# A change to a kernel

A Trainium2 kernel in Tile. Each change is traced through the code before it is run; then its result is given, and at the end why.

## The inputs

From the reference program:

~~~python
kernel_name = 'mk_cond_resid_d1_seqx_r2_26c2ff'
_drawn_inputs = setup_inputs
def setup_inputs(seed: int=0):
    np.random.seed(seed)
    _w = jnp.asarray
    def _rec_inputs():
        import jax
        import jax.numpy as jnp
        _rk = jax.random.key(seed)
        x = -0.000125 + 0.9999 * jax.random.normal(jax.random.fold_in(_rk, 1), (32, 512, 512), jnp.float32)
        _lenS = 512 - jax.random.randint(jax.random.fold_in(_rk, 7), (32,), 0, max(1, 512 // 4) + 1, jnp.int32)
        _lenS2 = 512 - jax.random.randint(jax.random.fold_in(_rk, 8), (32,), 0, max(1, 512 // 4) + 1, jnp.int32)
        cond_1024 = -0.00493535 + 1.00056 * jax.random.normal(jax.random.fold_in(_rk, 11), (32, 512), jnp.float32)
        return (x, cond_1024)
    x, cond_1024 = _rec_inputs()
    def _L0_cond_setup():
        import jax, jax.numpy as jnp
        import numpy as np
        import math
        N, T, D, H = (64, 256, 512, 512)
        def lstm_forward(x, h0, Wx, Wh, b):
            Hd = h0.shape[1]
            xW = jnp.einsum('ntd,dg->ntg', x, Wx) + b
            c0 = jnp.zeros_like(h0)
            def step(carry, xw_t):
                prev_h, prev_c = carry
                a = xw_t + prev_h @ Wh
                i = jax.nn.sigmoid(a[:, :Hd])
                f = jax.nn.sigmoid(a[:, Hd:2 * Hd])
                o = jax.nn.sigmoid(a[:, 2 * Hd:3 * Hd])
                g = jnp.tanh(a[:, 3 * Hd:])
                next_c = f * prev_c + i * g
                next_h = o * jnp.tanh(next_c)
                return ((next_h, next_c), next_h)
            (_, _), hs = jax.lax.scan(step, (h0, c0), jnp.swapaxes(xW, 0, 1))
            return jnp.swapaxes(hs, 0, 1)
        key = jax.random.key(seed)
        k1, k2, k3, k4 = jax.random.split(key, 4)
        x = jax.random.normal(k1, (N, T, D), dtype=jnp.float32)
        h0 = jax.random.normal(k2, (N, H), dtype=jnp.float32)
        Wx = jax.random.normal(k3, (D, 4 * H), dtype=jnp.float32) / math.sqrt(D)
        Wh = jax.random.normal(k4, (H, 4 * H), dtype=jnp.float32) / math.sqrt(H)
        b = jnp.zeros((4 * H,), dtype=jnp.float32)
        return {'x': x, 'h0': h0, 'Wx': Wx, 'Wh': Wh, 'b': b}
    _L0_cond_all = _L0_cond_setup()
    _L0_cond_in = {k: v for k, v in _L0_cond_all.items() if k in ('Wx', 'Wh', 'b')}
    del _L0_cond_all
    return {'x': x, 'cond_1024': cond_1024, 'L0_cond_Wx': _L0_cond_in['Wx'], 'L0_cond_Wh': _L0_cond_in['Wh'], 'L0_cond_b': _L0_cond_in['b']}
def setup_inputs(seed=0):
    import zlib
    import numpy as np
    out = dict(_drawn_inputs(seed))
    spreads = {'L0_cond_b': (0.0, 0.1)}
    factors = {}
    for name, (base, spread) in spreads.items():
        noise = np.random.default_rng([zlib.crc32(name.encode()), seed]).standard_normal(out[name].shape)
        drawn = base * np.exp(spread * noise) if base else spread * noise
        out[name] = jnp.asarray(drawn.astype(out[name].dtype))
    for name, factor in factors.items():
        out[name] = (out[name] * factor).astype(out[name].dtype)
    return out
~~~

## The kernel

This version passes the check below. Parts that the changes do not touch are left out, as marked.

~~~python
from bisect import insort
from contextlib import ExitStack
from itertools import count as count_from
import concourse.bass as bass
import concourse.tile as tile
from concourse import mybir
from concourse._compat import with_exitstack
F32 = mybir.dt.float32
AF = mybir.ActivationFunctionType
PSUM = bass.MemoryType.PSUM
DRAM = bass.MemoryType.DRAM
P = 128
B = 32
T = 512
NJ = 4
G = 4
IFG = 3 * P
ROW = 8
NROWS = T // ROW
C = 256
MO = 4
A_OPS = [('add', 2, 3), ('add', 1, 8), ('add', 0, 9), ('add', 6, 7), ('sub', 11, 0), ('sub', 6, 4), ('sub', 13, 2), ('sub', 12, 1), ('add', 1, 3), ('add', 13, 16), ('add', 5, 8), ('add', 3, 5), ('add', 4, 18), ('sub', 6, 0), ('sub', 4, 11), ('add', 5, 22), ('add', 19, 21), ('sub', 7, 19)]
A_OF = [0, 8, 0, 1, 9, 10, 11, 1, 12, 14, 15, 17, 16, 5, 13, 18, 2, 19, 20, 4, 21, 22, 23, 24, 25, 7]
B_OF = [[(2, 1), (3, 1)], [(6, 1)], [(3, 1), (0, -1)], [(4, 1), (6, 1)], [(0, 1), (6, 1)], [(0, 1)], [(1, 1), (3, 1)], [(4, 1), (7, -1)], [(1, 1), (3, 1), (4, 1), (6, 1), (5, -1), (7, -1)], [(3, 1), (0, -1)], [(4, 1), (6, 1), (5, -1), (7, -1)], [(0, 1), (7, -1)], [(4, 1), (0, -1)], [(5, 1)], [(3, 1), (7, -1)], [(1, 1), (6, 1), (2, -1)], [(2, 1), (6, -1)], [(1, 1), (6, 1), (2, -1), (5, -1)], [(2, 1), (1, -1)], [(1, 1)], [(0, 1), (2, 1), (5, 1), (7, 1), (1, -1), (3, -1), (4, -1), (6, -1)], [(1, 1), (3, 1), (7, -1)], [(7, 1)], [(1, 1), (4, 1), (6, 1), (2, -1), (5, -1), (7, -1)], [(4, 1), (7, -1)], [(5, 1), (7, 1), (1, -1), (3, -1)]]
C_OPS = [('sub', 4, 1), ('sub', 26, 3), ('sub', 26, 5), ('sub', 2, 28), ('sub', 3, 28), ('sub', 0, 29), ('sub', 29, 7), ('sub', 6, 32), ('add', 3, 32), ('sub', 33, 8), ('add', 8, 0), ('sub', 9, 27), ('add', 35, 10), ('sub', 11, 7), ('add', 37, 39), ('add', 27, 12), ('add', 39, 12), ('sub', 14, 40), ('sub', 13, 15), ('sub', 1, 15), ('sub', 16, 44), ('add', 1, 16), ('sub', 46, 17), ('sub', 45, 18), ('add', 13, 19), ('sub', 19, 49), ('sub', 20, 2), ('sub', 52, 42), ('sub', 21, 19), ('add', 6, 54), ('add', 14, 55), ('add', 14, 54), ('add', 53, 22), ('add', 55, 22), ('sub', 23, 17), ('add', 56, 60), ('add', 58, 61), ('add', 24, 61), ('add', 52, 63), ('sub', 63, 36), ('sub', 25, 57), ('sub', 25, 65)]
C_OF = [30, 38, 31, 34, 41, 48, 47, 43, 62, 50, 51, 59, 64, 66, 67, 56]
R = len(A_OF)
PAIR_A_OPS = [('add', 0, 1), ('add', 2, 3), ('add', 0, 3), ('sub', 1, 3), ('sub', 2, 0), ('sub', 5, 0), ('sub', 1, 9)]
PAIR_A_OF = [4, 5, 0, 1, 0, 3, 6, 7, 8, 8, 9, 3, 5, 10]
PAIR_B = [22, 5, 19, 13, 14, 12, 11, 24, 2, 16, 26, 17, 18, 1]
PAIR_C_OPS = [('add', 2, 3), ('add', 0, 4), ('add', 1, 4), ('add', 1, 5), ('add', 0, 5), ('add', 18, 6), ('sub', 16, 6), ('add', 19, 7), ('add', 20, 8), ('add', 2, 10), ('add', 23, 9), ('sub', 24, 11), ('add', 23, 12), ('add', 24, 12), ('add', 26, 13)]
PAIR_C_OF = [21, 14, 28, 15, 17, 25, 27, 22]
B_OF.append([(1, 1), (6, 1), (2, -1)])
PER = ROW * MO
HEAD = 6 * ROW
TAIL = 2 * ROW
NSB = (T - HEAD - TAIL) // PER
END = HEAD + NSB * PER
assert END + TAIL == T
LEAD = 25
NODES = 10
FIXED = 160
ROOM = 4300
FIRST_SUMS = 1200
BETWEEN = 1300
HEAD_ROOM = 5000
FILL_ROOM = 3000
HALF_ROOM = 2000
SPACING = 5
LATE_ORDER = (1, 0, 2, 3, (0, (0, 1)), (0, (2, 3)))
COPIED = (23, 24, 25)
SLACK = [2, 2, 2, 8]
PAIR_SLACK = [2, 6]
AHEAD = 5
RAW_FIRST = 4
def rows_by_use():
    found = []
    def visit(v):
        if v < 2 * MO:
            found.append(v // 2)
        else:
            visit(A_OPS[v - 2 * MO][1])
            visit(A_OPS[v - 2 * MO][2])
    for v in A_OF:
        visit(v)
    return list(dict.fromkeys(found))
ROWS_AT = rows_by_use()
PAIR_ROW = 2
UNITS = (
    [(0, 0), (1, 0)]
    + [(0, j) for j in range(1, NJ)]
    + [(1, j) for j in range(1, NJ)]
    + [(i, j) for i in range(2, PAIR_ROW) for j in range(NJ)]
)
EARLY = 2
RESIDENT = (0, 1, 5)
B_AT = [B_OF.index(b) for b in B_OF]
B_OPS = [
# ... lines 79 to 111 left out
    -26,
    (3, "add", 4, 6),
    -4,
    (4, "add", 0, 6),
    -5,
    (0, "add", 2, 3),
    -1,
]
def check_sums():
    value = {b: {b: 1} for b in range(8)}
    for op in B_OPS:
        if isinstance(op, int):
            continue
        n, how, a, b = op
        total = dict(value[a])
        for block, sign in value[b].items():
            total[block] = total.get(block, 0) + (sign if how == "add" else -sign)
        value[8 + n] = {block: sign for block, sign in total.items() if sign}
    for n, terms in enumerate(B_OF):
        assert len(terms) == 1 or value[8 + B_AT[n]] == dict(terms)
check_sums()
PAIR_AT = len(UNITS)
PAIRS = len(PAIR_A_OF)
SECOND_AT = PAIR_AT + PAIRS
OFF = 16
START_STEP = HEAD - LEAD
START = START_STEP + OFF
UNIT_AT = list(range(len(UNITS)))
def second_begin(n):
    return n + n * (START - SECOND_AT - PAIRS) // PAIRS
def begin(n):
    half, at = divmod(n, R // 2)
    return PER // 2 * half + at + (at >= 5) + (at >= 9)
def streamed(n):
    return len(B_OF[n]) > 1 or B_OF[n][0][0] not in RESIDENT
LAST = START + PER * (NSB - 1) + begin(R - 1)
HALVES = LAST + 3 - OFF
LOAD_AT = (2, 14, 15)
EARLY_SUMS = (
    (12, 2, 5, None, "sub", 4, 0),
    (16, 4, 6, 0, "sub", 2, 6),
    (7, 5, 6.5, 2, "sub", 4, 7),
    (2, 5, 7, 3, "sub", 3, 0),
    (15, 6, 7.5, 1, "sub", 1, 8),
    (17, 7, 8.5, 3, "sub", 9, 5),
    (18, 7, 9, 2, "sub", 2, 1),
    (14, 8, 9.5, None, "sub", 3, 7),
    (11, 8, 10, None, "sub", 0, 7),
)
LATE_SUMS = (
    (0, 16, 18, "add", 2, 3, True),
    (4, 19, 20, "add", 0, 6, True),
    (3, 22, 23, "add", 4, 6, True),
    (10, 25, 26, "sub", 8, 5, False),
    (10, 25, 27, "sub", 8, 7, True),
    (8, 29, 30, "add", 8, 1, False),
    (8, 29, 31, "add", 8, 3, True),
    (6, 33, 34, "add", 1, 3, True),
    (21, 36, 37, "sub", 8, 7, True),
    (25, 39, 40, "sub", 5, 8, True),
    (23, 44, 45, "sub", 8, 2, False),
    (23, 44, 46, "add", 8, 1, True),
    (20, 48, 49, "sub", 0, 8, False),
    (20, 48, 50, "sub", 8, 3, True),
)
RELOADS = ((42, 10),)
SINGLES = ((23, 22, 7), (24, 1, 6))
RELEASES = ((26, 4), (27, 6), (40, 7), (51, 2), (51, 3))
ROWS_IN = (0, 1, 2, 10)
DIRECT = (14, 12, 11)
EARLY_SINGLES = (1, 22)
XW_AT = 11
LATE_ROW = END // ROW
LATE_END = END + ROW + 4
LATE_AT = [LAST + 2 + SPACING * u for u in range(NJ + 2)]
LATE_PLAN = (
    ((1, 0), (1, 1), (5, 0)),
    ((5, 1), (6, 0), (6, 1)),
    ((7, 0), (7, 1)),
    ((2, 0), (2, 1), (3, 0)),
    ((3, 1), (4, 0), (4, 1)),
)
FILL_FROM, FILL_TO = LAST + 4, T - 3 + OFF
class Scheme:
    def __init__(self, mo, a_ops, a_of, b_of, c_ops, c_of, begin, late5, copied, slack):
        self.mo, self.a_ops, self.a_of, self.b_of, self.c_ops, self.c_of = mo, a_ops, a_of, b_of, c_ops, c_of
        self.begin, self.late5 = begin, late5
        r = self.r = len(a_of)
        self.node_uses = [a_of.count(v) for v in range(2 * mo + len(a_ops))]
        for _, a, b in a_ops:
            self.node_uses[a] += 1
            self.node_uses[b] += 1
        ready = list(range(r))
        for _, a, b in c_ops:
            ready.append(max(ready[a], ready[b]))
        self.by_ready = {n: [r + i for i in range(len(c_ops)) if ready[r + i] == n] for n in range(r)}
        uses = self.uses = [0] * len(ready)
        self.copied = set()
        for i, (_, a, b) in enumerate(c_ops):
            n = ready[r + i]
            uses[a] += 1
            uses[b] += 1
            for v, other in ((a, b), (b, a)):
                if v < r and (v != n or other == v or n in copied):
                    self.copied.add(v)
        for v in c_of:
            uses[v] += 1
            if v < r:
                self.copied.add(v)
        users = {v: [r + i for i, (_, a, b) in enumerate(c_ops) if v in (a, b)] for v in range(len(ready))}
        at_half = self.at_half = set()
        for v in range(len(ready) - 1, r - 1, -1):
            n = ready[v]
            if (n in c_ops[v - r][1:] and n not in copied) or any(ready[u] == n and u in at_half for u in users[v]):
                at_half.add(v)
        def done_at(n):
            return begin(n) + 4
        limit = self.limit = {}
        for v in range(len(ready) - 1, r - 1, -1):
            n = ready[v]
            limit[v] = min(
                [limit[u] if u not in at_half else done_at(ready[u]) for u in users[v]]
                + [done_at(n) + 1 + slack[at // NJ] for at, u in enumerate(c_of) if u == v]
            )
            if v not in at_half and limit[v] < done_at(n) + 2:
                at_half.add(v)
class Run:
    def __init__(self, scheme, at, row):
        self.scheme, self.at, self.row = scheme, at, row
CYCLE = Scheme(
    MO, A_OPS, A_OF, list(range(R)), C_OPS, C_OF, begin, lambda n: n % (R // 2) in (4, 8, 12), COPIED, SLACK
)
FIRST_PAIR, SECOND_PAIR = (
    Scheme(2, PAIR_A_OPS, PAIR_A_OF, PAIR_B, PAIR_C_OPS, PAIR_C_OF, begin, lambda n: False, (), slack)
    for begin, slack in ((lambda n: n, [2, 2]), (second_begin, PAIR_SLACK))
)
RUNS = [Run(FIRST_PAIR, PAIR_AT, PAIR_ROW), Run(SECOND_PAIR, SECOND_AT, PAIR_ROW + 2)] + [
    Run(CYCLE, START + PER * sb, HEAD // ROW + MO * sb) for sb in range(NSB)
]
AT_FIRST = ((4, (4,)), (3, (2, 3)), (2, (7,)), (0, (1,)), (1, (6,)), (0, (5,)))
IN_STEPS = ((4, (4,)), (2, (7,)), (0, (1,)), (1, (6,)), (0, (5,)), (1, (5,)), (3, (2, 3)))
# ... lines 253 to 264 left out
):
    nc = tc.nc
    const = ctx.enter_context(tc.tile_pool(name="const", bufs=1))
    xpool = ctx.enter_context(tc.tile_pool(name="xpool", bufs=7))
    spool = ctx.enter_context(tc.tile_pool(name="spool", bufs=4))
    rpool = ctx.enter_context(tc.tile_pool(name="rpool", bufs=1))
    upool = ctx.enter_context(tc.tile_pool(name="upool", bufs=1))
    opool = ctx.enter_context(tc.tile_pool(name="opool", bufs=2))
    work = ctx.enter_context(tc.tile_pool(name="work", bufs=1))
    dram = ctx.enter_context(tc.tile_pool(name="dram", bufs=1, space=DRAM))
    psum = ctx.enter_context(tc.tile_pool(name="psum", bufs=1, space=PSUM))
    gates = [psum.tile([P, G * P], F32, name=f"gates_{i}") for i in range(2)]
    accs = [psum.tile([P, 2, C], F32, name=f"acc_{i}") for i in range(2)]
    p5 = psum.tile([P, 2, C], F32, name="p5")
    pps = [psum.tile([P, 2, C], F32, name=f"pp_{i}") for i in range(3)]
    bias_t = const.tile([P, G * NJ], F32, name="bias_t")
    bias_sb = const.tile([P, G * P], F32, name="bias_sb")
    h_init = const.tile([P, NJ, B], F32, name="h_init")
    wh_sb = const.tile([P, NJ, NJ, 2 * C], F32, name="wh_sb")
    raw_sb = const.tile([P, 8, 4, C], F32, name="raw_sb")
    raw = [raw_sb[:, i] for i in range(8)]
    tt_sb = const.tile([P, 8, 4, C], F32, name="tt_sb")
    tt_ = [tt_sb[:, i] for i in range(8)]
    rows, xw, stored = {}, {}, {}
    def load_row(i, a=0, b=ROW, queue=nc.sync):
        if i not in rows:
            rows[i] = xpool.tile([P, ROW, NJ, B], F32, name=f"row_{i}", tag="row")
        queue.dma_start(
            out=rows[i][:, a:b].rearrange("p t q b -> p (t q b)"),
            in_=x[i][:, a * P : b * P],
        )
    xr = {}
    def load_residual(t):
        m = xr[t] = xr[t + 1] = opool.tile([P, 2, NJ, B], F32, name=f"xr_{t}", tag="xr")
        i, a = divmod(t, ROW)
        nc.sync.dma_start(
            out=m.rearrange("p t q b -> p (t q b)"),
            in_=x[i][:, a * P : (a + 2) * P],
        )
    load_row(0, 0, 4, nc.scalar)
    load_row(0, 4, 8, nc.scalar)
    c_init = work.tile([P, P], F32, name="c_init", tag="c", bufs=2)
# ... lines 307 to 321 left out
    def t_pair(j):
        w, t = raw_sb[:, j::NJ], tt_sb[:, j::NJ]
        return [
            lambda: nc.vector.tensor_sub(t[:, :, 0::3], w[:, :, 1::2], w[:, :, 0:2]),
            lambda: nc.vector.tensor_sub(t[:, :, 1], w[:, :, 3], t[:, :, 0]),
            lambda: nc.vector.tensor_sub(t[:, :, 2], w[:, :, 2], t[:, :, 1]),
        ]
    def t_sums(i):
        w, t = raw[i], tt_[i]
        return [
            lambda: nc.vector.tensor_sub(t[:, 0::3], w[:, 1::2], w[:, 0:2]),
            lambda: nc.vector.tensor_sub(t[:, 1], w[:, 3], t[:, 0]),
            lambda: nc.vector.tensor_sub(t[:, 2], w[:, 2], t[:, 1]),
        ]
    def raw_factor(i, s):
        return raw[i][:, {1: 0, 2: 2, 3: 3}[s]] if s in (1, 2, 3) else tt_[i][:, {4: 2, 5: 0, 6: 1, 7: 3}[s]]
    PLACE = {1: (0, 0), 5: (0, 1), 6: (0, 2), 4: (1, 0), 7: (1, 1), 2: (1, 2), 3: (1, 3)}
    kept = {
        n: (
            dram.tile([P, 3 * C], F32, name=f"keep_a_{n}"),
            dram.tile([P, 4 * C], F32, name=f"keep_b_{n}"),
        )
        for n in range(len(B_OF))
        if streamed(n) and B_AT[n] == n
    }
    def keep(n, parts):
        a, b = kept[n]
        if len(parts) == 2:
            nc.sync.dma_start(out=a, in_=parts[0].rearrange("p n c -> p (n c)"))
            nc.sync.dma_start(out=b, in_=parts[1].rearrange("p n c -> p (n c)"))
            return
        a, b = (t.rearrange("p (n c) -> p n c", c=C) for t in kept[n])
        for to, part in zip((a[:, 0:1], a[:, 1:3], b[:, 0:2], b[:, 2:4]), parts):
            nc.sync.dma_start(out=to, in_=part)
    def parts_of(i):
        return raw[i][:, 0:1], tt_[i][:, 0:2], tt_[i][:, 2:4], raw[i][:, 2:4]
    def ring(n, name):
        return (
            rpool.tile([P, 3, C], F32, name=f"wa_{name}", tag="wa", bufs=3),
            rpool.tile([P, 4, C], F32, name=f"wb_{name}", tag="wb", bufs=4),
        )
    def views(t):
        a, b = t
        return (a[:, 0:1], a[:, 1:3]) + ((b[:, 0:2], b[:, 2:4]) if b is not None else ())
    def sources(u):
        return parts_of(u) if isinstance(u, int) else u if len(u) == 4 else views(u)
    def combine(engine, to, how, a, b, parts):
        for part in parts:
            fn = engine.tensor_add if how == "add" else engine.tensor_sub
            fn(sources(to)[part], sources(a)[part], sources(b)[part])
    state = {}
    A_PART, B_PART, WHOLE = (0, 1), (2, 3), (0, 1, 2, 3)
    scratch = []
    def scratch_tile(i):
        return xpool.tile([P, ROW, NJ, B], F32, name=f"scratch_{i}", tag="row").rearrange("p t q b -> p (t q b)")
    def scratch_set(a, b):
        return a.rearrange("p (n c) -> p n c", c=C)[:, 0:3], b.rearrange("p (n c) -> p n c", c=C)
    late, stored_sums = [], set()
    def keep_now(n, t):
        keep(n, sources(t) if isinstance(t, int) else t)
        stored_sums.update((n, half) for half in range(2))
    def make(n, at, by, to, how, a, b, keeps=True):
        done = []
        def part(k):
            t = to()
            combine(nc.vector, t, how, a() if callable(a) else a, b() if callable(b) else b, (k,))
            done.append(k)
            if keeps and len(t) == 4:
                dst = kept[n][k // 2].rearrange("p (n c) -> p n c", c=C)
                nc.sync.dma_start(out=dst[:, ((0, 1), (1, 3), (0, 2), (2, 4))[k][0] : ((0, 1), (1, 3), (0, 2), (2, 4))[k][1]], in_=t[k])
            elif keeps and k % 2:
                nc.sync.dma_start(out=kept[n][k // 2], in_=t[k // 2].rearrange("p n c -> p (n c)"))
            if keeps and k % 2:
                stored_sums.add((n, k // 2))
        for k in range(4):
            push(
                by + k / 8,
                (1 if k == 0 else 2) * C,
                lambda k=k: part(k),
                lambda _, k=k: state["window"] >= at and len(done) == k,
            )
    def in_ring(n):
        job = jobs[PAIR_AT + PAIR_B.index(n)]
        def to():
            if not hasattr(job, "ring"):
                job.ring = ring(None, f"make_{n}")
            return job.ring
        return to
    S = [lambda i=i: scratch[i] for i in range(5)]
    def reload(n, t):
        for to, k in zip(t, kept[n]):
            nc.sync.dma_start(out=to.rearrange("p n c -> p (n c)"), in_=k)
    def head(v):
        state["window"] = v
        if v == 2:
            tiles = []
            for i in range(2):
                k = PAIR_ROW + 1 + i
                rows[k] = xpool.tile([P, ROW, NJ, B], F32, name=f"row_{k}", tag="row")
                tiles.append(scratch_tile(i))
            unit_free.append(rows[PAIR_ROW + 2].rearrange("p (h t) q b -> p h (t q b)", h=2))
            scratch.extend(ring(None, name) for name in ("early_0", "early_1"))
            in_ring(12)()
            extra.append(tiles[0].rearrange("p (h c) -> p h c", h=2))
            scratch.append(scratch_set(tiles[1], tiles[0]))
            spread = [upool.tile([P, 2, C], F32, name=f"early_{i}", tag="xw", bufs=4) for i in range(4)]
            scratch.append((spread[0][:, 0:1], *spread[1:]))
            late.append(tiles[1])
            for args in EARLY_SUMS:
                n, at, by, to, how, a, b = args
                make(n, at, by, S[to] if isinstance(to, int) else in_ring(n), how, *(u if u < 8 else S[u - 8] for u in (a, b)))
        if v == PAIR_AT + 4:
            pair_free.extend(
                spool.tile([P, 2, 2 * C], F32, name=f"slot_h{i}", tag="sums", bufs=2) for i in range(2)
            )
        if v == PAIR_AT + 5:
            pair_free.extend(t for t in unit_free if any(t is u for u in spare + pair_slots))
            pair_free.append(extra[0])
        if v == OFF:
            scratch.append(scratch_set(late[0], scratch_tile(2)))
            for n, at, by, how, a, b, keeps in LATE_SUMS:
                make(n, at, by, S[4], how, *(u if u < 8 else S[4] for u in (a, b)), keeps)
        for at, n in RELOADS:
            if v == at:
                reload(n, scratch[4])
        for at, n, i in SINGLES:
            if v == at:
                keep_now(n, i)
        for at, i in RELEASES:
            if v == at:
                free.extend(as_slot(t[i]) for t in (raw, tt_))
        if v == SECOND_AT + 8:
            assert len(pair_free) == 6
            pair_free[:] = [t for t in pair_free if t is not extra[0]]
            for t in pair_free:
                if any(t is u for u in pair_slots):
                    node_free.extend(pair[:, e] for pair, u in zip(node_pairs[3:], pair_slots) if u is t for e in range(2))
                else:
                    free.append(t)
            pair_free.clear()
    def inner_sums(a, s):
        v = nc.vector
        return [s[:, g] for g in range(4)], [
            lambda: v.tensor_add(s[:, 0], a(1, 0), a(1, 1)),
            lambda: v.tensor_sub(s[:, 1], s[:, 0], a(0, 0)),
            lambda: v.tensor_sub(s[:, 2], a(0, 0), a(1, 0)),
            lambda: v.tensor_sub(s[:, 3], a(0, 1), s[:, 1]),
        ]
    def block(src):
        return lambda g, e: src[:, 4 * g : 4 * g + 4, e]
    def raw_block(i, k):
        return rows[i][:, :, 2 * k : 2 * k + 2]
    due, order = [], count_from(0)
    def push(window, columns, fn, ready):
        insort(due, (window, next(order), columns, fn, ready))
    def run_due(v, room):
        i = spent = 0
        while i < len(due):
            window, _, columns, fn, ready = due[i]
            if window > v and (columns + FIXED > room - spent or not ready(v)):
                i += 1
                continue
            assert ready(window)
            due.pop(i)
            fn()
            spent += columns + FIXED
            i = 0
        return spent
    nodes, node_uses = {}, {}
    node_pairs = [const.tile([P, 2, ROW, 2, B], F32, name=f"nodes_{i}") for i in range(NODES // 2)]
    node_free = [pair[:, e] for pair in node_pairs[:3] for e in range(2)]
    def node(sb, v):
        if v < 2 * sb.scheme.mo:
            return raw_block(sb.row + v // 2, v % 2)
        return nodes[sb, v]
    def node_done(sb, v):
        if v < 2 * sb.scheme.mo:
            return
        node_uses[sb, v] -= 1
        if node_uses[sb, v] == 0:
            node_free.append(nodes.pop((sb, v)))
    def push_sums(job, sb, n):
        mo, a_ops, a_of = sb.scheme.mo, sb.scheme.a_ops, sb.scheme.a_of
        def want(v):
# ... lines 506 to 511 left out
            def make():
                dst = nodes[sb, v] = node_free.pop(0)
                fn = nc.vector.tensor_add if how == "add" else nc.vector.tensor_sub
                fn(dst, node(sb, a), node(sb, b))
                node_done(sb, a)
                node_done(sb, b)
            push(
                job.w,
                4 * P,
                make,
                lambda _: len(node_free) > 0 and all(u < 2 * mo or (sb, u) in nodes for u in (a, b)),
            )
        want(a_of[n])
        s = job.sums = [None] * 4
        def push_sum(i, fn):
            def go():
                s[i] = spool.tile([P, 4, B], F32, name=f"s{i}_{sb.at}_{n}", tag=f"s{i}", bufs=(4, 6, 4, 4)[i])
                fn(nc.vector, block(node(sb, a_of[n])))
            push(
                job.w + i,
                P,
                go,
                lambda v: v + 1 >= job.w + i
                and (a_of[n] < 2 * mo or (sb, a_of[n]) in nodes)
                and (i % 2 == 0 or s[i // 2] is not None),
            )
        push_sum(0, lambda v, a: v.tensor_add(s[0], a(1, 0), a(1, 1)))
# ... lines 539 to 541 left out
    def left(a, s, sums):
        if s in (1, 2, 4):
            return a(*{1: (0, 0), 2: (0, 1), 4: (1, 1)}[s])
        return sums[{5: 0, 6: 1, 7: 2, 3: 3}[s]]
    jobs = {}
    count = 0
    def new_job(w, late5=False):
        nonlocal count
        job = Job()
        job.w, job.w5 = w, w + late5
        job.acc = accs[w % 2][:, w // 2 % 2]
        job.pp = pps[2 * count % 3], pps[(2 * count + 1) % 3]
        count += 1
        jobs[w] = job
        return job
    def product(job, s, part=None):
        early = job.w < EARLY
        first = gates[job.w].rearrange("p (n c) -> p n c", c=C) if early else job.pp[0]
# ... lines 560 to 568 left out
        for m, (a, w) in enumerate(job.factors(s)):
            if part not in (None, m):
                continue
            for t in range(4):
# ... lines 573 to 580 left out
    def products(v):
        for late, ss in AT_FIRST if v < OFF else IN_STEPS:
            job = jobs.get(v - late)
            for s in ss if job and job.w < LATE_AT[0] else ():
                if job.w < EARLY and s not in (4, 7):
# ... lines 586 to 588 left out
                if s == 4:
                    job.release()
        for late, parts in enumerate(LATE_PLAN):
            job = jobs.get(v - late)
            for s, part in parts if job and job.w >= LATE_AT[0] else ():
                product(job, s, part)
# ... lines 595 to 608 left out
    def evacuate_at_first(v):
        finish_halves(v)
        second_sum(v)
        third_sum(v)
        job = jobs.get(v - 1)
        if job and job.w >= EARLY:
            copy_first(job)
            copy_fifth(job)
    def finish_halves(v):
        taken = 0
        for half, late in ((1, 5), (0, 4)):
            job = jobs.get(v - late)
            if job:
                taken += job.finish(half)
        return taken
    def second_sum(v):
        job = jobs.get(v - 2)
        if not job or job.w < EARLY:
            return 0
        nc.vector.tensor_add(job.pu[:, 1], job.acc, job.p5)
        return C + FIXED
    def third_sum(v):
        job = jobs.get(v - 3)
        if not job:
            return 0
        if job.w >= EARLY:
            nc.scalar.copy(job.pp[0], job.pu)
        nc.scalar.copy(job.pp[1][:, 0], job.acc)
        nc.vector.tensor_add(job.pp[1][:, 1], job.acc, job.p5)
        return C + FIXED
    def copy_first(job):
        job.pu = upool.tile([P, 2, C], F32, name=f"pu_{job.w}", tag="pu", bufs=4)
        nc.scalar.copy(job.pu[:, 0], job.acc)
    def copy_fifth(job):
        job.p5 = upool.tile([P, C], F32, name=f"p5_{job.w}", tag="p5", bufs=4)
        nc.scalar.copy(job.p5, p5[:, job.w if job.w < EARLY else 0])
    spare = [const.tile([P, 2, 2 * C], F32, name="slot")]
# ... lines 646 to 651 left out
    def as_slot(t):
        return t.rearrange("p (h n) c -> p h (n c)", h=2)
    def store(i, j, f):
        if i not in stored:
            stored[i] = dram.tile([ROW, P, 2 * C], F32, name=f"xw_{i}", tag="xw", bufs=8)
        to = stored[i].rearrange("(g t) p c -> t p g c", g=2)
        for t in range(4):
            nc.sync.dma_start(out=to[t, j * B : (j + 1) * B], in_=f[t * B : (t + 1) * B])
    def store_half(i, h, js, f):
        if i not in stored:
            stored[i] = dram.tile([ROW, P, 2 * C], F32, name=f"xw_{i}", tag="xw", bufs=8)
        to = stored[i].rearrange("(u g t) p c -> u t p g c", u=2, g=2)
        for at, j in enumerate(js):
            for t in range(2):
                lo = (2 * at + t) * B
                nc.sync.dma_start(out=to[h, t, j * B : (j + 1) * B], in_=f[lo : lo + B])
    def half_block(src, h):
        return lambda g, e: src[:, 4 * h + 2 * g : 4 * h + 2 * g + 2, e]
    def half_factors(i, h, js, made):
        return lambda s: [
            (left(half_block(raw_block(i, k), h), s, made[k]), [raw_factor(NJ * k + j, s) for j in js])
            for k in range(2)
        ]
    def finish_unit(job, i, j, pool=unit_free):
        def finish(half):
# ... lines 677 to 683 left out
            if half:
                if isinstance(j, tuple):
                    store_half(i, *j, job.f)
                else:
                    store(i, j, job.f)
                pool.append(job.f)
            return 0
        return finish
    sums, left_uses, moved = {}, {}, set()
    def last_use(sb, v):
        c = sb.scheme
        return [u for u in (c.c_ops[v - c.r][1:] if v >= c.r else ()) if left_uses.get((sb, u)) == 1 and u not in c.c_of]
    def slot(sb, v):
        ends = last_use(sb, v)
        if ends:
            sums[sb, v] = sums[sb, ends[0]]
            moved.add((sb, ends[0]))
        else:
            sums[sb, v] = sb.pool.pop(0)
        left_uses[sb, v] = sb.scheme.uses[v]
    def used(sb, v):
        if (sb, v) in left_uses:
            left_uses[sb, v] -= 1
            if left_uses[sb, v] == 0:
                f = sums.pop((sb, v))
                if (sb, v) not in moved:
                    sb.pool.append(f)
    def put_out(sb, v):
        for at, u in enumerate(sb.scheme.c_of):
            if u == v:
                i, j = divmod(at, NJ)
                store(sb.row + i, j, sums[sb, v])
                used(sb, v)
    def add(c, v):
        return nc.vector.tensor_add if c.c_ops[v - c.r][0] == "add" else nc.vector.tensor_sub
    def finish_late(job, i, j):
        finish = finish_unit(job, i, j, free)
        def both(half):
            return finish(0) + finish(1) if half else 0
        return both
    def finish_product(job, sb, n):
        c = sb.scheme
        def finish(half):
# ... lines 727 to 731 left out
            def source(v):
                return pp if v == n else sums[sb, v][:, half]
# ... lines 734 to 747 left out
            for v in c.by_ready[n]:
# ... lines 749 to 751 left out
                def go(v=v):
                    _, a, b = c.c_ops[v - c.r]
                    slot(sb, v)
                    add(c, v)(sums[sb, v], sums[sb, a], sums[sb, b])
                    used(sb, a)
                    used(sb, b)
                    put_out(sb, v)
                push(
                    sb.at + c.limit[v] - 0.5,
                    8 * P,
                    go,
                    lambda at, v=v: all((sb, u) in sums for u in c.c_ops[v - c.r][1:])
                    and (last_use(sb, v) or len(sb.pool) > (at < sb.at + c.limit[v] - 0.5)),
                )
            return taken
        return finish
    def flat(bank):
        return bank if len(bank.shape) == 2 else bank.rearrange("p n c -> p (n c)")
    def direct(t, bank, qs=range(4), cols=slice(0, 2 * C)):
        i, a = divmod(t, ROW)
# ... lines 772 to 782 left out
    def keep_direct(t, bank, room):
        xw[t] = room
        nc.vector.tensor_add(xw[t], flat(bank), bias_sb)
    pieces = [(t, q, e) for t in range(LATE_END, T) for q in range(NJ) for e in (slice(0, C), slice(C, 2 * C))]
    whole, given = [], [0, 0]
    total = len(pieces) + len(LATE_AT) * sum(len(parts) for parts in LATE_PLAN)
    tail_banks = accs[(LATE_AT[0] + 1) % 2], pps[(2 * (len(UNITS) + 2 * PAIRS + R * NSB) + 2) % 3]
    def tail_room():
        if not node_free:
            f = free.pop(0)
            node_free.extend(f[:, e].rearrange("p (t e b) -> p t e b", t=ROW, e=2) for e in range(2))
        return node_free.pop(0).rearrange("p t e b -> p (t e b)")
    def tail_products(v):
# ... lines 796 to 802 left out
        while pieces and given[0] < goal:
# ... lines 804 to 806 left out
            if q == NJ - 1 and cols.stop == 2 * C:
                whole.append(t)
    def fill_bias(t):
        xw[t] = upool.tile([P, G * P], F32, name=f"xw_{t}", tag="xw", bufs=4)
        nc.scalar.copy(xw[t], bias_sb)
    def load_xw(t):
        i, a = divmod(t, ROW)
        nc.gpsimd.dma_start(out=xw[t], in_=stored[i][a], accum_op=mybir.AluOpType.add)
    halves = gates[HALVES % 2], gates[(HALVES + 1) % 2]
    HP = P // 2
    def half(a, m):
        return a.rearrange("p (g u) -> p g u", u=P)[:, :, m * HP : (m + 1) * HP]
    def bank_half(m):
        return halves[m][:, 0 : G * HP].rearrange("p (g u) -> p g u", u=HP)
    def seed_half(t, m):
        if t < T:
            nc.scalar.copy(bank_half(m), half(xw[t], m))
    def seed_first(t):
        if t == HALVES:
            seed_half(t, 0)
        elif t < HALVES:
            nc.scalar.copy(gates[t % 2][:, 0:IFG], xw[t][:, 0:IFG])
    def seed_last(t):
        if t == HALVES:
            seed_half(t, 1)
        elif t < HALVES:
            nc.scalar.copy(gates[(t + 1) % 2][:, IFG:], xw[t][:, IFG:])
    state.update(c=c_init, ht=h_init)
    ig = work.tile([P, P], F32, name="ig")
    def h_part(t):
        for g, cols in ((gates[t % 2], slice(0, IFG)), (gates[(t + 1) % 2], slice(IFG, G * P))):
            for k in range(NJ):
                for j in range(NJ):
                    nc.tensor.matmul(
                        g[j * B : (j + 1) * B, cols],
                        state["ht"][:, k, :],
                        wh_sb[:, k, j, cols],
                        start=False,
                        stop=True,
                        skip_group_check=True,
                    )
    def h_halves(t):
        for ks in ((0, 1), (2, 3)):
            for m in range(2):
                for k in ks:
                    for j in range(NJ):
                        nc.tensor.matmul(
                            bank_half(m)[j * B : (j + 1) * B],
                            state["ht"][:, k, :],
                            half(wh_sb[:, k, j], m),
                            start=False,
# ... lines 858 to 860 left out
    def x_last():
        state["x"] = work.tile([P, P], F32, name="x_last")
        nc.vector.transpose(state["x"], xr[T - 1][:, 1].rearrange("p q b -> p (q b)"))
    def cell(t):
        n, tt = divmod(t, ROW)
        s = work.tile([P, G, P], F32, name=f"s_{t}", tag="s")
        fc = work.tile([P, P], F32, name=f"fc_{t}", tag="fc")
        c = work.tile([P, P], F32, name=f"c_{t}", tag="c", bufs=2)
        tc_t, h = ig, fc
        ht = work.tile([P, NJ, B], F32, name=f"ht_{t}", tag="ht", bufs=3)
# ... lines 871 to 874 left out
        nc.scalar.activation(s[:, 3], o, AF.Sigmoid)
        nc.vector.tensor_mul(fc, s[:, 1], state["c"])
        nc.vector.tensor_mul(ig, s[:, 0], s[:, 2])
        nc.vector.tensor_add(c, fc, ig)
        nc.scalar.activation(tc_t, c, AF.Tanh)
        nc.vector.tensor_mul(h, s[:, 3], tc_t)
        nc.vector.transpose(ht.rearrange("p q b -> p (q b)"), h)
        state["c"], state["ht"] = c, ht
        put_step(t)
    def cell_halves(t):
        n, tt = divmod(t, ROW)
        s = work.tile([P, G, P], F32, name=f"s_{t}", tag="s")
        fc = work.tile([P, P], F32, name=f"fc_{t}", tag="fc")
        c = work.tile([P, P], F32, name=f"c_{t}", tag="c", bufs=2)
        ht = work.tile([P, NJ, B], F32, name=f"ht_{t}", tag="ht", bufs=3) if t < T - 1 else None
        us = [slice(m * HP, (m + 1) * HP) for m in range(2)]
        def gates_of(m):
            g, u = bank_half(m), us[m]
            nc.scalar.activation(s[:, 0:2, u], g[:, 0:2], AF.Sigmoid)
            nc.scalar.activation(s[:, 2, u], g[:, 2], AF.Tanh)
            nc.scalar.activation(s[:, 3, u], g[:, 3], AF.Sigmoid)
        def sums_of(m):
            u = us[m]
            nc.vector.tensor_mul(fc[:, u], s[:, 1, u], state["c"][:, u])
            nc.vector.tensor_mul(ig[:, u], s[:, 0, u], s[:, 2, u])
            nc.vector.tensor_add(c[:, u], fc[:, u], ig[:, u])
        def end_of(m):
            u = us[m]
            nc.vector.tensor_mul(fc[:, u], s[:, 3, u], ig[:, u])
            if t == T - 1:
                nc.vector.tensor_add(ig[:, u], fc[:, u], state["x"][:, u])
            else:
                nc.vector.transpose(ht[:, 2 * m : 2 * m + 2].rearrange("p q b -> p (q b)"), fc[:, u])
# ... lines 908 to 924 left out
        end_of(1)
        state["c"], state["ht"] = c, ht
        put_step(t)
    def put_step(t):
        n, tt = divmod(t, ROW)
        ht = state["ht"]
        if tt % 2 == 0:
            state["oc"] = opool.tile([P, 2, NJ, B], F32, name=f"oc_{t}", tag="oc")
        (nc.gpsimd if t < T - 3 else nc.vector).tensor_add(state["oc"][:, tt % 2], xr[t][:, tt % 2], ht)
        if tt % 2 == 1 or t == T - 2:
            m = tt % 2 + 1
            nc.sync.dma_start(
                out=out[n][:, (tt + 1 - m) * P : (tt + 1) * P],
                in_=state["oc"][:, 0:m].rearrange("p t q b -> p (t q b)"),
            )
    for u, (i, j) in zip(UNIT_AT, UNITS):
        job = new_job(u)
        job.kind = (i, j)
    for run in RUNS:
        for n in range(run.scheme.r):
            job = new_job(run.at + run.scheme.begin(n), run.scheme.late5(n))
            job.kind = (run, n)
    for w, j in zip(LATE_AT, LATE_ORDER):
        job = new_job(w, True)
        job.kind = (None, j)
        job.acc, job.pp = jobs[LATE_AT[0]].acc, jobs[LATE_AT[0]].pp
    head_sums = {}
    def prepare(v):
        job = jobs.get(v)
        ops = []
        if job is None or job.w >= PAIR_AT:
            return ops
        i, j = job.kind
        x = lambda g, e: rows[i][:, 4 * g : 4 * g + 4, e::2]
        if i not in head_sums:
            both = spool.tile([P, 4, 4, 2, B], F32, name=f"s_h{i}", tag="sums", bufs=2)
            head_sums[i], ops = inner_sums(x, both)
        job.factors = lambda s: [
            (left(x, s, head_sums[i])[:, :, k], raw_factor(NJ * k + j, s)) for k in range(2)
        ]
        job.finish = finish_unit(job, i, j)
        job.release = lambda: None
        return ops
    later = [w for w in sorted(jobs) if w >= PAIR_AT]
    def announce(v):
        while later and later[0] <= v + AHEAD:
            job = jobs[later.pop(0)]
            describe(job, *job.kind)
    def describe_half(job, h, js):
        row = LATE_ROW + 1
        if not late_half:
            def begin():
                f = free.pop(0).rearrange("p k (g t b) -> p k g t b", g=8, t=2)
                for k in range(2):
                    made, more = inner_sums(half_block(raw_block(row, k), h), f[:, k, 0:4])
                    late_half.append(made)
                    half_ops.extend(more)
                half_ops.pop(0)()
            for m in range(8):
                push(
                    job.w - 3 + m / 4,
                    P // 2,
                    lambda m=m: begin() if m == 0 else half_ops.pop(0)(),
                    lambda v, m=m: v >= job.w - 3 and (len(half_ops) == 8 - m or m == 0),
                )
        job.factors = lambda s: half_factors(row, h, js, late_half)(s)
        job.finish = finish_late(job, row, (h, js))
    late_half, half_ops = [], []
    def describe_late(job, j):
        def make(i):
            def begin():
                if not late_pairs:
                    assert len(node_free) == NODES
                    node_free.clear()
                    late_pairs.extend(node_pairs)
                tt_[i] = late_pairs.pop(0).rearrange("p m t e b -> p (m t e b)").rearrange("p (n c) -> p n c", c=C)
                ops.extend(t_sums(i))
                ops.pop(0)()
            ops = []
            late_made[i] = []
            for m, columns in enumerate((2 * C, C, C)):
                def go(m=m):
                    (begin if m == 0 else ops.pop(0))()
                    late_made[i].append(m)
                push(
                    job.w - 2 + 0.75 * m,
                    columns,
                    go,
                    lambda v, m=m: v >= LAST + 4 and len(late_made[i]) == m,
                )
        if isinstance(j, tuple):
# ... lines 1016 to 1020 left out
        if job.w == LATE_AT[0]:
            def both():
                f = free.pop(0).rearrange("p k (g t b) -> p k g t b", g=4, t=4)
                for k in range(2):
                    head_sums[LATE_ROW, k], more = inner_sums(block(raw_block(LATE_ROW, k)), f[:, k])
                    late_ops.extend(more)
                late_ops.pop(0)()
            for m in range(8):
                push(
                    job.w - 2 + m / 4,
                    P,
                    lambda m=m: both() if m == 0 else late_ops.pop(0)(),
                    lambda v, m=m: v >= job.w - 2 and (len(late_ops) == 8 - m or m == 0),
                )
        job.factors = lambda s: [
# ... lines 1036 to 1039 left out
    def describe(job, sb, n):
        if sb is None:
            describe_late(job, n)
            return
        factor = B_AT[sb.scheme.b_of[n]]
        job.factor, job.kept = factor, kept.get(factor)
        direct = sb.scheme is FIRST_PAIR and factor in DIRECT
        if direct or factor in EARLY_SINGLES and sb.scheme in (FIRST_PAIR, SECOND_PAIR) and job.w < SECOND_AT + 4:
            job.kept = None
        if direct:
            right = lambda s: job.ring[PLACE[s][0]][:, PLACE[s][1]]
        elif job.kept is None:
            right = lambda s: raw_factor(B_OF[factor][0][0], s)
        else:
# ... lines 1054 to 1060 left out
    def fetch(v):
        job = jobs.get(v + 2)
        if job and LATE_AT[0] > job.w >= PAIR_AT and job.kept:
            assert {(job.factor, 0), (job.factor, 1)} <= stored_sums, (v, job.factor)
            job.ring = [rpool.tile([P, 3, C], F32, name=f"wa_{job.w}", tag="wa", bufs=3), None]
            nc.sync.dma_start(out=job.ring[0].rearrange("p n c -> p (n c)"), in_=job.kept[0])
        job = jobs.get(v)
        if job and LATE_AT[0] > job.w >= PAIR_AT and job.kept:
            job.ring[1] = rpool.tile([P, 4, C], F32, name=f"wb_{job.w}", tag="wb", bufs=4)
# ... lines 1070 to 1072 left out
        for i in [i for i in range(8) if i not in RESIDENT][2 * (v - LAST) - 2 : 2 * (v - LAST)] if v > LAST else ():
# ... lines 1074 to 1076 left out
            else:
                raw[i] = rpool.tile([P, 4, C], F32, name=f"raw_again_{i}", tag="wb", bufs=4)
# ... lines 1079 to 1084 left out
    with tc.manual_schedule():
        warm = work.tile([P, G, P], F32, name="warm", tag="s")
# ... lines 1087 to 1093 left out
                z.unsqueeze(1).to_broadcast([P, times, z.shape[1]]),
                start=True,
                stop=True,
            )
        made = [prepare(v) for v in range(EARLY)]
        first, second = jobs[0], jobs[1]
        parts = [t_sums(i) for i in (0, NJ)]
        for k in range(2):
            product(first, 1, k)
            product(first, 2, k)
        copy_first(first)
        for op in parts[0]:
            op()
        made[0].pop(0)()
        parts[1].pop(0)()
        made[0].pop(0)()
        parts[1].pop(0)()
        product(first, 5)
        copy_fifth(first)
        product(first, 6)
        made[0].pop()()
        product(first, 3)
        product(second, 1)
        copy_first(second)
        product(second, 2)
        nc.vector.tensor_add(first.pu[:, 1], first.acc, first.p5)
        parts[1].pop()()
        made[0].pop()()
        for op in (*made[1][:2], made[1][3], made[1][2]):
            op()
        product(second, 5)
        copy_fifth(second)
        product(second, 6)
        product(second, 3)
        more = [op for j in range(1, NJ) for op in t_pair(j)]
        more.pop(0)()
        nc.vector.tensor_add(second.pu[:, 1], second.acc, second.p5)
        for v in range(EARLY, OFF):
            head(v)
            if v == NJ + 2:
                nc.vector.transpose(
                    bias_sb.rearrange("p (m l) -> p m l", l=B),
                    bias_t.unsqueeze(2).to_broadcast([P, G * NJ, B]),
                )
            if v == XW_AT - 1:
                for t in range(4):
                    fill_bias(t)
            announce(v)
            if v == XW_AT:
                for t in range(3):
                    load_xw(t)
            run_due(v + 1, 0)
            evacuate_at_first(v)
            for op in prepare(v):
                op()
            for op in more[: NJ + EARLY - v - (v == EARLY)]:
                more.pop(0)()
            run_due(v + 1, FILL_ROOM if v < PAIR_AT else 0)
            products(v)
            fetch(v)
        seed_first(0)
        seed_last(0)
        seed_first(1)
        for k in range(T):
            if k % 2 == 0 and k + 2 < T:
                load_residual(k + 2)
            (h_part if k < HALVES else h_halves)(k)
            v = k + OFF
            if v < START + 14:
                head(v)
            announce(v)
            for op in prepare(v):
                op()
            room = HEAD_ROOM if v < START - 4 else ROOM if k < HALVES - 1 else HALF_ROOM
            run_due(v, room - evacuate(v, room))
            products(v)
            tail_products(v)
            if k + 3 < LATE_END:
                load_xw(k + 3)
            fetch(v)
            if k == T - 2:
                x_last()
            if k + 4 < LATE_END:
                fill_bias(k + 4)
            (cell if k < HALVES else cell_halves)(k)
            seed_first(k + 2)
            seed_last(k + 1)
        assert not due
_INS = ["x", "cond_1024", "L0_cond_Wx", "L0_cond_Wh", "L0_cond_b"]
def _laid_out(name, a):
    import numpy as _np
    if name == "x":
        a = a.reshape(B, NROWS, ROW, NJ, NJ, B).transpose(1, 3, 5, 2, 4, 0).reshape(NROWS, P, ROW * P)
    elif name == "cond_1024":
        a = a.reshape(B, NJ, NJ, B).transpose(1, 3, 2, 0).reshape(P, P)
# ... lines 1189 to 1198 left out
def kernel(**inputs):
# ... lines 1200 to 1206 left out
    for name in _INS:
        a = _laid_out(name, _np.asarray(inputs[name]))
        arrays[f"in_{name}_dram"] = a
        args.append(nc.dram_tensor(f"in_{name}_dram", a.shape, _mybir.dt.from_np(a.dtype), kind="ExternalInput").ap())
    args.append(nc.dram_tensor("out_0_dram", (NROWS, P, ROW * P), F32, kind="ExternalOutput").ap())
# ... lines 1212 to 1221 left out
~~~

## The check

Each version is built for the chip and then run in the instruction-level simulator with its race detector on. The run must end, and the outputs must be finite and agree with the reference within bounds. A version can fail by a data race, a semaphore race, a deadlock, NaN or inf, wrong values, a read of memory that it has not written, or a refusal by the build. The simulator fills memory that was never written with NaN and refuses most reads of bytes that still belong to an earlier tile. Tile gives a tile its slot at its first write; tiles of one tag take their slots in the order in which the code first writes them, while other ready work may be reordered; a deadlock over slots is found when the kernel is built.

## Change 1, to the kernel above

~~~diff
--- before.py
+++ after.py
@@ -26,9 +26,9 @@
 C_OF = [30, 38, 31, 34, 41, 48, 47, 43, 62, 50, 51, 59, 64, 66, 67, 56]
 R = len(A_OF)
 PAIR_A_OPS = [('add', 0, 1), ('add', 2, 3), ('add', 0, 3), ('sub', 1, 3), ('sub', 2, 0), ('sub', 5, 0), ('sub', 1, 9)]
-PAIR_A_OF = [4, 5, 0, 1, 0, 3, 6, 7, 8, 8, 9, 3, 5, 10]
-PAIR_B = [22, 5, 19, 13, 14, 12, 11, 24, 2, 16, 26, 17, 18, 1]
-PAIR_C_OPS = [('add', 2, 3), ('add', 0, 4), ('add', 1, 4), ('add', 1, 5), ('add', 0, 5), ('add', 18, 6), ('sub', 16, 6), ('add', 19, 7), ('add', 20, 8), ('add', 2, 10), ('add', 23, 9), ('sub', 24, 11), ('add', 23, 12), ('add', 24, 12), ('add', 26, 13)]
+PAIR_A_OF = [4, 5, 0, 3, 0, 6, 1, 7, 8, 8, 9, 3, 5, 10]
+PAIR_B = [22, 5, 19, 12, 14, 11, 13, 24, 2, 16, 26, 17, 18, 1]
+PAIR_C_OPS = [('add', 2, 6), ('add', 0, 4), ('add', 1, 4), ('add', 1, 3), ('add', 0, 3), ('add', 18, 5), ('sub', 16, 5), ('add', 19, 7), ('add', 20, 8), ('add', 2, 10), ('add', 23, 9), ('sub', 24, 11), ('add', 23, 12), ('add', 24, 12), ('add', 26, 13)]
 PAIR_C_OF = [21, 14, 28, 15, 17, 25, 27, 22]
 B_OF.append([(1, 1), (6, 1), (2, -1)])
 PER = ROW * MO
@@ -153,10 +153,10 @@
     (7, 5, 6.5, 2, "sub", 4, 7),
     (2, 5, 7, 3, "sub", 3, 0),
     (15, 6, 7.5, 1, "sub", 1, 8),
-    (17, 7, 8.5, 3, "sub", 9, 5),
+    (14, 7, 8.5, None, "sub", 3, 7),
     (18, 7, 9, 2, "sub", 2, 1),
-    (14, 8, 9.5, None, "sub", 3, 7),
-    (11, 8, 10, None, "sub", 0, 7),
+    (11, 8, 9.5, None, "sub", 0, 7),
+    (17, 8, 10, 3, "sub", 9, 5),
 )
 LATE_SUMS = (
     (0, 16, 18, "add", 2, 3, True),
@@ -450,7 +450,7 @@
         for at, i in RELEASES:
             if v == at:
                 free.extend(as_slot(t[i]) for t in (raw, tt_))
-        if v == SECOND_AT + 8:
+        if v == SECOND_AT + 7:
             assert len(pair_free) == 6
             pair_free[:] = [t for t in pair_free if t is not extra[0]]
             for t in pair_free:
@@ -1135,13 +1135,11 @@
                     bias_sb.rearrange("p (m l) -> p m l", l=B),
                     bias_t.unsqueeze(2).to_broadcast([P, G * NJ, B]),
                 )
-            if v == XW_AT - 1:
-                for t in range(4):
-                    fill_bias(t)
+            if XW_AT <= v + 1 < XW_AT + 4:
+                fill_bias(v + 1 - XW_AT)
             announce(v)
-            if v == XW_AT:
-                for t in range(3):
-                    load_xw(t)
+            if XW_AT <= v < XW_AT + 3:
+                load_xw(v - XW_AT)
             run_due(v + 1, 0)
             evacuate_at_first(v)
             for op in prepare(v):
~~~

### Trace

1. The hunks, in order.
 - Hunk 1 permutes the pair scheme: `PAIR_A_OF`, `PAIR_B` and operand numbers in `PAIR_C_OPS`. It touches the job windows of the first and second pair, and the rings found by `in_ring`.
 - Hunk 2 reorders `EARLY_SUMS`. Sum 14 becomes (7, 8.5), sum 11 (8, 9.5) and sum 17 (8, 10). It touches tags "wa", "wb" and "xw", and the `kept` DRAM tiles.
 - Hunk 3 returns the first pair's slots at `SECOND_AT + 7` instead of `+ 8`.
 - Hunk 4 spreads `fill_bias(0..3)` over v = 10..13 and `load_xw(0..2)` over v = 11..13. It touches tag "xw" (4 slots) and `stored[0]`.

2. Algebra of hunk 1. The old products were 3 = (A 1, B 13), 5 = (A 3, B 12) and 6 = (A 6, B 11). The new ones are 3 = (3, 12), 5 = (6, 11) and 6 = (1, 13). The relabelling is therefore old 3 to 6, old 5 to 3, old 6 to 5. In `PAIR_C_OPS`, `('add', 2, 3)` becomes (2, 6), (1, 5) becomes (1, 3), (0, 5) becomes (0, 3), (18, 6) becomes (18, 5) and (16, 6) becomes (16, 5). No other operand names 3, 5 or 6. The values are preserved.

3. New windows. `PAIR_ROW = 2` gives `len(UNITS)` = 2 + 3 + 3 = 8, so PAIR_AT = 8, SECOND_AT = 22, START = 39. The first pair has begin n, so B 12 is job 11 (was 13), 14 is job 12, 11 is job 13 (was 14) and 13 is job 14 (was 11). A node 6 is `('add', 0, 3)` on raw blocks only, so its earlier use needs no other node.
 Sum 12 has by = 5, so it is written well before window 11. Factor 13 is block 5, which is in `RESIDENT`, so no fetch is added.

4. Values of hunk 2. 17 is `"sub", 9, 5`, that is S[1] - raw 5. S[1] holds 15 = 1 - (2 - 6), so 17 = 1 + 6 - 2 - 5, which matches `B_OF[17]`. Between 15 and 17 nothing writes S[1]: 14 and 11 go to their own rings, 18 goes to S[2]. 17 is first fetched for the pair at job 19 (v = 17), long after. Values and stores close.

5. When do these sums issue? `make` pushes keys by + k/8, and `run_due` walks the keys in order. In the loop `for v in range(EARLY, OFF)` the calls are `run_due(v + 1, 0)` and `run_due(v + 1, FILL_ROOM if v < PAIR_AT else 0)`.
 From v = 8 on the room is 0, so only keys at or below v + 1 run. Sum 14 (8.5 to 8.875) runs at v = 7 or 8. Sum 11 is not ready before window 8 and its keys are 9.5 to 9.875, so all four parts run at v = 9. Sum 17 has keys 10, 10.125, 10.25, 10.375: part 0 runs at v = 9 after all of 11, and parts 1 to 3 run at v = 10.

6. Does hunk 4 fit that timing? S[3] is `spread`, four "xw" tiles, and 17 writes part k into tile k. At v = 10, `fill_bias(0)` is issued before `run_due(11, 0)`, when 17 parts 1 to 3 are still to come. Only spread[0] is finished: its last write is 17 part 0 at v = 9, followed by its keep DMA. One slot is free for xw_0. At v = 11 the other three are finished, and xw_1, xw_2, xw_3 come at v = 11, 12, 13. Tag "xw" closes.

7. The loads: `load_xw(0)` at v = 11 reads `stored[0]`. Units of row 0 are windows 0, 2, 3, 4, and half 1 finishes with late 5, the last at v = 9. The remaining loads come later still. Each load accumulates onto a bias filled one window earlier. This closes.

8. Tag "wa", 3 slots. The first writers in code order are: 12's ring (`in_ring(12)()`, sum 12), early_0 (S[0], sum 16), early_1 (S[1], sum 15), then 14's ring, then 11's ring. Question: does each have a free slot at its first write?
 12, early_0 and early_1 fill the three. Early_0 is last read by 15 (keys 7.5 to 7.875, done by v = 7, ahead of 14 in key order). So 14's `wa` takes early_0's slot.
 The next first write is 11 part 0 at v = 9. The slots belong to:
 - 14's ring, whose product is in window 12;
 - 12's ring, read by `right = lambda s: job.ring[PLACE[s][0]]...`, with s = 1 and 5 at v = 11 and s = 6 at v = 12;
 - early_1, which 17 still reads.

9. Which parts of 17 read early_1's `wa`? `views` gives `a[:, 0:1], a[:, 1:3]` as parts 0 and 1. Part 0 issues at v = 9 after 11, part 1 at v = 10. Both are VectorE subtractions, as is 11 part 0. So 11 part 0 waits for a slot that only later VectorE instructions (17 parts 0 and 1), or PE products at v = 11 to 13, can release.
 The code is inside `tc.manual_schedule()`, which points to VectorE issuing in the order written, so an instruction that waits for a slot holds the releasers behind it. The other candidates, the rings of 12 and 14, need PE products of windows 11 to 13, issued after further VectorE work. None escapes.

10. Could 17 part 0 come ahead of 11 part 0 in issue order? Both become ready at window 8 and both cost C + FIXED, but 9.5 is below 10, so `run_due` always takes 11 first. Could the builder reorder 17 ahead while 11 waits? The code is inside `tc.manual_schedule()`, which points to program order. How much it may reorder is not printed, so a remainder of doubt stays.
 Before the change, 17 had by = 8.5 and ran at v = 8 ahead of 14 and 11, releasing early_1 just in time for 11's ring. The count of 3 was exact.

11. Tag "wb", 4 slots: 12, early_0, early_1 and 14 fill it, and 11 takes early_0's slot, which is released after 15. This closes. Only "wa" is short by one.

12. Hunk 3: at v = 29, `assert len(pair_free) == 6`. The last product of the first pair is window 21, with half 1 at v = 26. The largest limit is done_at(13) + 1 + 2 = 20, so a queued sum would have a key of at most 8 + 20 - 0.5 = 27.5 and run by v = 28. So the slots are back before `head(29)`. The line choosing `sb.pool` for the second pair is left out, as is most of `finish_product`. The clearing of `pair_free` while the second pair is still running indicates another pool. Nothing printed breaks here.

13. Weighing. Algebra, stored sums, "xw" and "wb" close. The fault met first is in "wa": sum 11 now takes its ring before sum 17 has finished with early_1, with three tiles live in three slots and the release behind the waiter on VectorE. The forecast is a deadlock over slots, found at build. The one way out is a builder that lifts 17 past 11.

Verdict before the run: it deadlocks (chance of passing: 14 in 100).

### Result

The version deadlocked.

~~~text
DeadlockException: Deadlock detected!
Tile wa_make_11_760 (needed by I-762, InstTensorTensor from kernel.py::371) is waiting for a slot of tag 'wa' of pool 'rpool' (bufs=3); all of that tag's slots are held by wa_early_1_304, wa_make_12_306, wa_make_14_623.
If the tiles on a line above must be live at the same time, raise bufs= for their tag or give some of them another tag.
  line 1210, in kernel: with _tile.TileContext(nc) as tc:
~~~

## Trying a fix

Steps 8 to 10 found this: wa_make_11_760 is step 9's waiter, and wa_make_12_306, wa_make_14_623 and wa_early_1_304 are the three owners of step 8. Sum 17 must finish reading early_1 before sum 11 first writes, so only those two rows swap times.

~~~diff
--- before.py
+++ after.py
@@ -156,6 +156,6 @@
     (14, 7, 8.5, None, "sub", 3, 7),
     (18, 7, 9, 2, "sub", 2, 1),
-    (11, 8, 9.5, None, "sub", 0, 7),
-    (17, 8, 10, 3, "sub", 9, 5),
+    (17, 8, 9.5, 3, "sub", 9, 5),
+    (11, 8, 10, None, "sub", 0, 7),
 )
 LATE_SUMS = (
~~~

All four parts of 17 now issue at v = 9 before part 0 of 11, freeing early_1, and all spread tiles are finished before `fill_bias(0)` at v = 10. Parts 1 to 3 of 11 move to v = 10, while its product starts at v = 13. The next "wa" fetch, at v = 13, can take 12's slot. A later hidden slot or value fault is the remaining risk, judged small. Chance of passing: 87 in 100.

The patched version passed the check.

The run confirms that the order 17, 11 builds and passes; the patched version was not run on a chip. The patch cures the fault and adds no order beyond the swap of two rows. It gives up part of hunk 2: sum 11 no longer goes ahead of 17, and its parts 1 to 3 issue at v = 10. The early slot return at `SECOND_AT + 7` passed only together with the other hunks and is not proven alone.

## Why change 1 failed

Where `tc.manual_schedule()` fixes each engine's order, a tile that takes a full tag's slot must be written after the last use of one of the slot owners, and that use must neither stand behind the waiting write on its engine nor depend on work that does. Here the write of 11's ring and the last reads of early_1, those of sum 17, both go through `combine(nc.vector, ...)`, and `tc.manual_schedule()` keeps VectorE's instructions in the order written.

Before the change, the row `(17, 7, 8.5, 3, "sub", 9, 5)` protected the lines: its key put the last reads of S[1] ahead of the ring writes of 14 and 11.

On a chip. The build stops while the instructions are being ordered, so no program exists and nothing reaches a chip.

The trace in hindsight. The forecast was right and for the real cause. Steps 8 and 9 decided it.

Step 10 is false in one timing: "17 had by = 8.5 and ran at v = 8". In the kernel that passed, 17 was ready from window 7, and the second `run_due` at v = 7 had `FILL_ROOM` 3000; its four parts cost 416 + 3 × 672 = 2432. By the printed keys nothing lies before it, so it ran at v = 7. The order against 14 and 11 stands.

The result settles step 10's doubt: the builder did not lift 17 past 11. Steps 7, 9 and 12 lean on partly left-out functions. The patched version passed with `SECOND_AT + 7` in it, which agrees with step 12.

To carry over. When a change reorders queued sums that share a tag with an exact slot count, list the tag's first writes in issue order. For each write inside `tc.manual_schedule()` that finds the tag full, check that at least one owner can be released: its last use must neither come after the waiting write on the same engine nor depend on work that does. A last use on another engine is fine under the same condition.
